# A change to a kernel

A Trainium2 kernel in raw Bass. Each change is traced through the code before it is run; then its result is given, and at the end why.

## The inputs

From the reference program:

~~~python
kernel_name = 'mk_flamingo_gated_d2_seqx_r8_9ca47d'
~~~

The reference program's inputs, by name, type and shape:

~~~text
x: float32 [16, 256, 128]
ctx_768: float32 [16, 1601, 96]
mask_BxS_bf1: bool [16, 256]
mask_BxS2_bf1: bool [16, 1601]
g_xattn: float32 [2]
g_ffn: float32 [2]
L0_xattn_Wq: float32 [128, 128]
L0_xattn_Wk: float32 [96, 128]
L0_xattn_Wv: float32 [96, 128]
L0_xattn_W_film_in: float32 [128, 256]
L0_xattn_b_film_in: float32 [256]
L0_xattn_W_film_out: float32 [128, 256]
L0_xattn_b_film_out: float32 [256]
L0_xattn_g_norm_in: float32 [128]
L0_xattn_b_norm_in: float32 [128]
L0_xattn_g_norm_out: float32 [128]
L0_xattn_b_norm_out: float32 [128]
L0_xattn_g_ffn: float32 [128]
L0_xattn_b_ffn: float32 [128]
L0_xattn_W1: float32 [128, 512]
L0_xattn_b1: float32 [512]
L0_xattn_W2: float32 [512, 128]
L0_xattn_b2: float32 [128]
L0_xattn_log_dt: float32 [128]
L0_xattn_A_re: float32 [128, 64]
L0_xattn_A_im: float32 [128, 64]
L0_xattn_C_re: float32 [128, 64]
L0_xattn_C_im: float32 [128, 64]
L0_xattn_D_skip: float32 [128]
L0_xattn_mod_gate: float32 []
L0_ffn_wg: float32 [128, 8]
L0_ffn_W: float32 [8, 128, 128]
L0_ffn_b: float32 [8, 128]
L1_xattn_w_q: float32 [128, 128]
L1_xattn_b_q: float32 [128]
L1_xattn_w_k: float32 [96, 128]
L1_xattn_b_k: float32 [128]
L1_xattn_w_v: float32 [96, 128]
L1_xattn_b_v: float32 [128]
L1_xattn_w_o: float32 [128, 128]
L1_xattn_b_o: float32 [128]
L1_ffn_Wg: float32 [128, 8]
L1_ffn_bg: float32 [8]
L1_ffn_W1: float32 [8, 128, 512]
L1_ffn_b1: float32 [8, 512]
L1_ffn_W2: float32 [8, 512, 128]
L1_ffn_b2: float32 [8, 128]
~~~

## The kernel

This version passes the check below. Parts that the changes do not touch are left out, as marked.

~~~python
from contextlib import ExitStack
import numpy as np
import concourse.bass as bass
from concourse import mybir
F32 = mybir.dt.float32
BF16 = mybir.dt.bfloat16
U8 = mybir.dt.uint8
U32 = mybir.dt.uint32
I32 = mybir.dt.int32
ALU = mybir.AluOpType
ACT = mybir.ActivationFunctionType
AX = mybir.AxisListType
P = 128
B, S, D = 16, 256, 128
T = B * S // P
QT = S // P
NK, C = 1601, 96
KT = -(-NK // P)
TAIL = NK - (KT - 1) * P
H0, DH0, TOPK = 4, 32, 32
NST, L = 64, S
H1, DH1 = 16, 8
E = 8
CAP = B * S // E
HID = 4 * D
SLOTS = T + E - 1
ROW = 2 * D + 4
EPS = 1e-5
BIG = 1e30
GONE = -3e38
GT = 4
NG = T // GT
PICK = 51
PIECES = [(c, min(PICK, NK - c)) for c in range(0, NK, PICK)]
# ... lines 35 to 41 left out
class Steps:
    def __init__(self, eng, sem):
        self.eng, self.sem, self.n = eng, sem, 0
    def add(self, ins):
        ins.then_inc(self.sem, 1)
        self.n += 1
        return ins
# ... lines 49 to 51 left out
    def link(self, ins):
        self.add(ins)
        self.after()
        return ins
    def restart(self):
        self.after()
        self.eng.sem_clear(self.sem)
        self.n = 0
def setup_phase(nc, a, k):
    with ExitStack() as ctx:
        def sb(name, shape, dt=F32):
            return ctx.enter_context(nc.sbuf_tensor(name, shape, dt))
        sems = []
        def sem(name):
            sems.append(ctx.enter_context(nc.semaphore(name)))
            return sems[-1]
# ... lines 68 to 96 left out
        modg = sb("modg", [P, 1])
# ... lines 98 to 104 stand in the diff
        dt_done, args_done, sins_done, mags_done = sem("dt_done"), sem("args_done"), sem("sins_done"), sem("mags_done")
# ... lines 106 to 113 left out
        def _(sp):
            for dst, src in ((wq[:, :], a["L0_xattn_Wq"]), (wk[:, :], a["L0_xattn_Wk"]), (wv[:, :], a["L0_xattn_Wv"]),
# ... lines 116 to 118 left out
                sp.dma_start(dst, src).then_inc(in_w, 16)
            for n, name in enumerate(("A_re", "A_im", "C_re", "C_im")):
                for c in range(2):
                    sp.dma_start(par_d[:, n, c, :], a["L0_xattn_" + name]).then_inc(in_par, 16)
            sp.dma_start(X[:, :, :], a["x"].rearrange("b (h p) d -> p (b h) d", p=P)).then_inc(in_x, 16)
# ... lines 124 to 140 left out
        def _(pool):
            g = nc.gpsimd
            st = Steps(pool, pool_step)
            for dst, name in ((gin, "L0_xattn_g_norm_in"), (bin_, "L0_xattn_b_norm_in"), (dt_b, "L0_xattn_log_dt")):
                pool.dma_start(dst[:, :], a[name].partition_broadcast(P)).then_inc(in_row, 16)
            pool.dma_start(modg[:, :], a["L0_xattn_mod_gate"].partition_broadcast(P)).then_inc(in_row, 16)
            for i, name in enumerate(("g_xattn", "g_ffn")):
                pool.dma_start(gates[:, 2 * i:2 * i + 2], a[name].partition_broadcast(P)).then_inc(in_row, 16)
            pool.dma_start(dskip[:, :], a["L0_xattn_D_skip"].unsqueeze(1)).then_inc(in_row, 16)
            for i, name in enumerate(("in", "out")):
                pool.dma_start(k.WVF[C:C + 1, 2 * D * i:2 * D * i + 2 * D],
                               a["L0_xattn_b_film_" + name].unsqueeze(0)).then_inc(in_row, 16)
# ... lines 153 to 345 left out
        with nc.Block() as clearing:
            @clearing.gpsimd
            def _(pool):
                for used in sems:
                    pool.sem_clear(used)
def attention0_phase(nc, a, k):
    NS = QT * H0
# ... lines 353 to 360 stand in the diff
        xT = sb("xT", [P, S])
        qT = [sb(f"qT{i}", [C + 1, H0, S]) for i in range(2)]
        sc = [sb(f"sc{i}", [P, NK]) for i in range(4)]
        pr = [sb(f"pr{i}", [P, NK]) for i in range(NS)]
        prT = sb("prT", [P, KT, P])
        diag = [sb(f"diag{i}", [P, P]) for i in range(NS)]
        top = sb("top", [P, 4, TOPK])
# ... lines 368 to 376 stand in the diff
        uT = sb("uT", [C + 1, P])
        fs = sb("fs", [P, 4 * D])
        kf = sb("kf", [P, NK])
        kpart = sb("kpart", [P, NK], BF16)
# ... lines 381 to 385 left out
        dps = ctx.enter_context(nc.psum_tensor("dps", [P, 512], F32))
        X0, XF, ident = k.X0, k.XF, k.ident
        ctx_in = [sem(f"ctx_in{i}") for i in range(2)]
# ... lines 389 to 401 stand in the diff
        PER = 17
        def prep_jobs(b, what):
            n = {"ctx": 4, "x": 1, "q": 2, "k": 4, "v": 4}[what]
            if first_batch(b):
                lo = {"ctx": 0, "x": 4, "q": 5, "k": 10, "v": 18}[what]
                return lo, lo + n
            lo = {"ctx": -3, "x": -11, "q": -10, "k": 9, "v": 18}[what]
            if isinstance(b, int) and b == 1 and what in ("x", "q"):
                lo += 1
            if isinstance(b, int) and b == B - 1:
                lo -= {"k": 3, "v": 7}.get(what, 0)
            return PER * b + lo, PER * b + lo + n
        def film_job(tile, b, last=False):
            return PER * b + ((10 if last else 13) if tile else 5)
# ... lines 416 to 422 stand in the diff
            step(0, 0, 1, True, False)
# ... lines 424 to 428 left out
        def _(sp):
            def load(b, par):
# ... lines 431 to 439 left out
                sp.dma_start(ctxT[par][C:C + 1, :], k.maskrow[bass.ds(b, 1), :]).then_inc(ctx_in[par], 16)
            def step(b, par, visit, first, last):
                if not last:
                    load(b + 1, 1 - par)
                for n in range(3):
                    sp.wait_ge(kparts_ready, 3 * b + n + 1)
                    sp.dma_start(k.keys[bass.ds(b, 1), n, :, :].rearrange("o p c -> (o p) c"),
                                 kpart[:, :]).then_inc(kparts_saved, 16)
                sp.wait_ge(misc_out, prep_jobs(b, "v")[1])
                sp.dma_start(k.values[bass.ds(b, 1), :, :].rearrange("o p c -> (o p) c"),
                             vs[:, :, :].rearrange("p n d -> p (n d)")).then_inc(vs_saved, 16)
# ... lines 451 to 453 left out
            sp.wait_ge(kparts_saved, 16 * 3 * B)
            sp.wait_ge(vs_saved, 16 * B)
        @block.gpsimd
        def _(pool):
# ... lines 458 to 467 left out
            def copy_x(b, par):
                st.link(g.tensor_copy(xn[par][:, :, :], X0[:, bass.ds(b * QT, QT), :]))
                pool.sem_inc(xn_ready, 1)
            def make_diag(b, s, first):
                pool.wait_ge(rden_ready, NS * b + s + 1)
# ... lines 473 to 479 stand in the diff
                st.link(g.tensor_tensor(x, x, fs[:, 0:D], ALU.mult))
                st.link(g.tensor_tensor(x, x, fs[:, D:2 * D], ALU.add))
# ... lines 482 to 513 stand in the diff
                film(T - QT + n, LAST_FILMS + n)
            pool.wait_ge(film_saved, 16 * T)
        @block.tensor
        def _(pe):
            t = nc.tensor
            def misc_job(job):
                if not (isinstance(job, int) and job == 0):
                    pe.wait_ge(misc_out, job)
# ... lines 522 to 556 left out
            def scores_of(b, par, s, j):
                if s == 0:
                    pe.wait_ge(misc_out, prep_jobs(b, "q" if first_batch(b) else "ctx")[1])
                if not (isinstance(j, int) and j == 0):
                    pe.wait_ge(scores_out, j)
                q = qT[par][:, s % H0, (s // H0) * P:(s // H0) * P + P]
                for c, n in CHUNKS:
                    ins = t.matmul(scores[:, c:c + n], q, ctxT[par][0:C + 1, c:c + n], start=True, stop=True)
# ... lines 565 to 571 stand in the diff
                for g in groups:
                    if not (isinstance(tile, int) and tile == 0 and g < 2):
                        pe.wait_ge(tps_out, TPG * tile + g - 1)
                    for kt in range(4 * g, min(4 * g + 4, KT)):
                        for h in range(H0):
                            ins = t.matmul(tps[g % 2][0:kn(kt), (kt % 4) * P:(kt % 4) * P + P],
                                           pr[s0 + h][:, kt * P:kt * P + kn(kt)], diag[s0 + h][:, :],
                                           start=(h == 0), stop=(h == H0 - 1))
                    ins.then_inc(tps_ready, 1)
            def times_ctx(tile, par):
                pe.wait_ge(tps_out, TPG * tile + TPG)
# ... lines 583 to 588 left out
                misc_job(job)
                t.matmul(misc[:, :], uT[:, :], k.WVF[:, :], start=True, stop=True).then_inc(misc_ready, 1)
# ... lines 591 to 597 stand in the diff
            prep_queries(0, 0)
            scores_of(0, 0, 0, 0)
            scores_of(0, 0, 1, 1)
            def step(b, par, visit, first, last):
                for s in range(NS):
                    if not (first and s == 0):
                        count_doubts((s - 1) % NS, NS * b + s - 1)
                    if s < NS - 2:
                        scores_of(b, par, s + 2, NS * b + s + 2)
                    elif not last:
                        scores_of(b + 1, 1 - par, s + 2 - NS, NS * b + s + 2)
# ... lines 609 to 634 left out
        def _(act):
            s_ = nc.scalar
            def misc_job(job):
                act.wait_ge(misc_ready, job + 1)
            def prep_ctx(b, par, groups):
                for g in groups:
                    c, n = CHUNKS[g]
                    misc_job(prep_jobs(b, "ctx")[0] + g)
                    s_.copy(ctxT[par][0:C, c:c + n], misc[0:C, 0:n]).then_inc(misc_out, 1)
            def prep_queries(b, par):
                job = prep_jobs(b, "x")[0]
                misc_job(job)
                s_.copy(xT[:, :], misc[:, 0:S]).then_inc(misc_out, 1)
                for g in range(2):
                    misc_job(job + 1 + g)
                    s_.copy(qT[par][0:C, 2 * g:2 * g + 2, :].rearrange("p h q -> p (h q)"),
                            misc[0:C, :]).then_inc(misc_out, 1)
            def prep_keys(b, groups):
                if groups[0] == 0 and not first_batch(b):
                    act.wait_ge(kparts_ready, 3 * b)
                for g in groups:
                    c, n = CHUNKS[g]
                    misc_job(prep_jobs(b, "k")[0] + g)
                    s_.activation(kf[:, c:c + n], misc[:, 0:n], ACT.Identity, bias=k.bk1[:, 0:1]).then_inc(misc_out, 1)
            def prep_values(b, groups):
                if groups[0] == 0 and not first_batch(b):
                    act.wait_ge(vs_saved, 16 * b)
                for g in groups:
                    misc_job(prep_jobs(b, "v")[0] + g)
                    n = min(4, KT - 4 * g)
                    rows_ = P if g < 3 else TAIL
                    s_.copy(vs[0:rows_, 4 * g:4 * g + n, :].rearrange("p n d -> p (n d)"),
                            misc[0:rows_, 0:n * P]).then_inc(misc_out, 1)
# ... lines 668 to 682 stand in the diff
                if groups[0] == 0 and not (isinstance(tile, int) and tile == 0):
                    act.wait_ge(ups_ready, tile)
                for g in groups:
                    act.wait_ge(tps_ready, TPG * tile + g + 1)
                    n = min(4, KT - 4 * g)
                    rows_ = P if g < 3 else TAIL
                    s_.copy(prT[0:rows_, 4 * g:4 * g + n, :].rearrange("p n q -> p (n q)"),
                            tps[g % 2][0:rows_, 0:n * P]).then_inc(tps_out, 1)
            def context_out(tile):
                act.wait_ge(ups_ready, tile + 1)
                if not (isinstance(tile, int) and tile == 0):
                    act.wait_ge(film_used, tile)
                s_.copy(uT[0:C, :], ups[0:C, 0:P]).then_inc(ups_out, 1)
            def film(tile, job):
                misc_job(job)
                if not (isinstance(tile, int) and tile == 0):
                    act.wait_ge(film_saved, 16 * tile)
                s_.copy(fs[:, :], misc[:, :]).then_inc(misc_out, 1)
# ... lines 701 to 704 left out
            def step(b, par, visit, first, last):
                for s in range(NS):
# ... lines 707 to 713 stand in the diff
                        probs_out(QT * b - 1, GROUPS[s])
                    if s == 3 and not first:
                        context_out(QT * b - 1)
                    if s - H0 in GROUPS:
                        probs_out(QT * b, GROUPS[s - H0])
                    if s == 7:
                        context_out(QT * b)
                    if s in (0, 4) and not first:
                        film(QT * b - (QT if s == 0 else 1), film_job(s // H0, b, last))
# ... lines 723 to 727 left out
                        prep_values(b, HALVES[s - 6])
# ... lines 729 to 736 stand in the diff
                    context_out(T - 1)
                film(T - QT + n, LAST_FILMS + n)
        @block.vector
# ... lines 740 to 769 stand in the diff
                    yield
            def step(b, par, visit, first, last):
# ... lines 772 to 776 left out
                for s in range(NS):
                    j = NS * b + s
                    if last and s == NS - 1:
                        ahead = iter(())
                    else:
                        dve.wait_ge(scores_out, j + 2)
                        dve.sem_inc(slot_begun, 1)
                        ahead = pieces_of(s + 1)
                    def link(ins):
                        st.add(ins)
                        done = st.n
                        for _ in range(2):
                            next(ahead, None)
# ... lines 790 to 823 stand in the diff
        toep = [ctx.enter_context(nc.sbuf_tensor(f"toep{i}", [P, CH, L], F32)) for i in range(2)]
        xc = [ctx.enter_context(nc.sbuf_tensor(f"xc{i}", [P, QT, CH, B], F32)) for i in range(2)]
        cv = [ctx.enter_context(nc.psum_tensor(f"cv{i}", [P, QT * CH * B], F32)) for i in range(2)]
        toep_in = [ctx.enter_context(nc.semaphore(f"toep_in{i}")) for i in range(2)]
        xc_ready, conv_done, conv_out, film_in, pool_passed = (
            ctx.enter_context(nc.semaphore(n)) for n in ("xc_ready", "conv_done", "conv_out", "film_in", "xc_passed"))
        XF, Y = k.XF, k.Y
        taps = bass.AP(k.kernpad.tensor, 1, [[1, P], [3 * P, D], [1, L]])
        flip = ctx.enter_context(nc.sbuf_tensor("flip", [P, P], F32))
        flip_ready, flipped, flip_out, flip_step = (ctx.enter_context(nc.semaphore(n)) for n in
# ... lines 834 to 844 left out
        def _(sp):
            def step(c, par, i, first):
                if not first:
                    sp.wait_ge(conv_done, c - 1)
                sp.dma_start(toep[par][:, :, :], taps[:, bass.ds(c * CH, CH), :]).then_inc(toep_in[par], 16)
# ... lines 850 to 853 left out
        def _(pool):
# ... lines 855 to 860 left out
            def step(c, par, i, first):
                if not first:
                    pool.wait_ge(conv_done, c - 1)
# ... lines 864 to 869 stand in the diff
            for g in range(NG):
# ... lines 871 to 888 left out
        def _(act):
            for g in range(NG):
                act.wait_ge(flipped, g + 1)
                nc.scalar.copy(group(XF, g).rearrange("p j d -> p (j d)"), cv[g % 2][:, :]).then_inc(flip_out, 1)
# ... lines 893 to 897 left out
class GroupNorm:
    def __init__(self, nc, ctx, name):
# ... lines 900 to 904 left out
        self.var_ready = ctx.enter_context(nc.semaphore(name + "_var_ready"))
        self.rstd_ready = ctx.enter_context(nc.semaphore(name + "_rstd_ready"))
# ... lines 907 to 933 left out
def ffn0_phase(nc, a, k):
    with ExitStack() as ctx:
        def sb(name, shape, dt=F32):
            return ctx.enter_context(nc.sbuf_tensor(name, shape, dt))
        def sem(name):
            return ctx.enter_context(nc.semaphore(name))
# ... lines 940 to 945 left out
        tp = ctx.enter_context(nc.psum_tensor("f_tp", [P, 512], F32))
        hp = [ctx.enter_context(nc.psum_tensor(f"f_hp{i}", [P, 512], F32)) for i in range(2)]
        op = [ctx.enter_context(nc.psum_tensor(f"f_op{i}", [P, GT, D], F32)) for i in range(2)]
        X, X0, Y, FO, ident = k.X, k.X0, k.Y, k.FO, k.ident
        n_in, n_out = GroupNorm(nc, ctx, "n_in"), GroupNorm(nc, ctx, "n_out")
        rows_in, hn_ready, tp_ready, hT_ready = sem("rows_in"), sem("hn_ready"), sem("tp_ready"), sem("hT_ready")
        hid_ready, gelu_done, out_ready, out_read, dve_step = (sem("hid_ready"), sem("gelu_done"), sem("out_ready"),
# ... lines 953 to 1033 left out
def mixture0_phase(nc, a, k):
    with ExitStack() as ctx:
        def sb(name, shape, dt=F32):
            return ctx.enter_context(nc.sbuf_tensor(name, shape, dt))
        def sem(name):
            return ctx.enter_context(nc.semaphore(name))
        def ps(name, shape):
            return ctx.enter_context(nc.psum_tensor(name, shape, F32))
# ... lines 1042 to 1049 left out
        prior = [sb(f"m_prior{i}", [P, GT + 1, E], BF16) for i in range(2)]
# ... lines 1051 to 1053 left out
        before, all1 = sb("m_before", [P, P], BF16), sb("m_all1", [P, P], BF16)
        tp, small = ps("m_tp", [P, 512]), ps("m_small", [P, 512])
        wp, bp = ps("m_wp", [P, 512]), ps("m_bp", [P, GT, D])
        ep = [ps(f"m_ep{i}", [P, 4, D]) for i in range(4)]
        X, ident = k.X, k.ident
# ... lines 1059 to 1061 left out
        centred, exp_done, oh_ready, loc_ready, wt_ready, wp_ready, wtT_ready, bias_ready = (
            sem("m_centred"), sem("m_exp_done"), sem("m_oh_ready"), sem("m_loc_ready"), sem("m_wt_ready"),
            sem("m_wp_ready"), sem("m_wtT_ready"), sem("m_bias_ready"))
        exp_ready, exp_read, group_done, dve_step = (sem("m_experts_ready"), sem("m_experts_read"), sem("m_group_done"),
# ... lines 1066 to 1142 left out
        def _(pe):
# ... lines 1144 to 1152 left out
            def bias(g, par, started):
# ... lines 1154 to 1186 left out
        def _(act):
            def bias(g):
# ... lines 1189 to 1201 left out
def queries_phase(nc, a, k):
    with ExitStack() as ctx:
        def sb(name, shape, dt=F32):
            return ctx.enter_context(nc.sbuf_tensor(name, shape, dt))
        def sem(name):
            return ctx.enter_context(nc.semaphore(name))
# ... lines 1208 to 1211 left out
        tp = [ctx.enter_context(nc.psum_tensor(f"q_tp{i}", [P, 512], F32)) for i in range(2)]
        qp = [ctx.enter_context(nc.psum_tensor(f"q_qp{i}", [P, 512], F32)) for i in range(2)]
        X, ident = k.X, k.ident
# ... lines 1215 to 1217 left out
        parts_ready, dve_step = sem("q_parts_ready"), sem("q_dve_step")
# ... lines 1219 to 1257 left out
        def _(act):
            def step(g, par, first):
# ... lines 1260 to 1262 left out
                nc.scalar.activation(qf[par][:, :], qp[par][:, :], ACT.Identity, bias=k.bq1[:, 0:1],
                                     scale=DH1 ** -0.5).then_inc(qf_ready, 1)
# ... lines 1265 to 1275 left out
def attention1_phase(nc, a, k):
# ... lines 1277 to 1279 left out
    HG = H1 // 4
# ... lines 1281 to 1286 left out
    with ExitStack() as ctx:
        def sb(name, shape, dt=F32):
            return ctx.enter_context(nc.sbuf_tensor(name, shape, dt))
        def sem(name):
            return ctx.enter_context(nc.semaphore(name))
# ... lines 1292 to 1308 left out
        X, ident = k.X, k.ident
# ... lines 1310 to 1315 left out
        pe_passed, pool_passed, ks_ready = sem("a_pe_passed"), sem("a_pool_passed"), sem("ks_ready")
        ao_ready, aoT_ready, dve_step, pool_step = sem("ao_ready"), sem("aoT_ready"), sem("a_dve_step"), sem("a_pool_step")
# ... lines 1318 to 1332 left out
        def walk(eng, do):
            count = [0]
# ... lines 1335 to 1340 left out
            def batch(b, par, visits, first, follow):
                count[0] = 0
                for g in range(HG):
                    mg = (g + 1) % HG
                    ahead = 1 if g < HG - 1 else 2
# ... lines 1346 to 1427 left out
        def _(sp):
            kall = k.keys.rearrange("b n (pr o d) c -> b o n d pr c", o=2, d=DH1)
            qall = k.queries.rearrange("n (pr o d) c -> o n d pr c", o=2, d=DH1)
            def load(b, par, g, started):
                if started:
                    sp.wait_ge(pv_done, KT * (HG * (b - 2) + g + 1))
                pr = slice(2 * g, 2 * g + 2)
# ... lines 1435 to 1565 left out
        def _(dve):
# ... lines 1567 to 1574 left out
            def maxima(b, par, visit, h, q, c, opens, job, buf):
                dve.wait_ge(work_ready, job + 1)
                both = buf[:, :].rearrange("p (i w) -> p i w", i=2)[:, :, 0:WIN]
                v.tensor_reduce(mx4[:, q, h:h + 2, c], both, AX.X, ALU.max).then_inc(work_read, 1)
                maxima.last = job
            def split_maxima(b):
                dve.wait_ge(work_read, maxima.last + 1)
                st.link(v.tensor_reduce(mneg[:, :, :], mx4[:, :, :, :], AX.X, ALU.max, negate=True))
                rest = mneg[:, :, :].rearrange("p q (h o) -> p q o h", o=2)
# ... lines 1584 to 1608 left out
            def output(b, job, buf):
                dve.wait_ge(work_ready, job + 1)
                x = X[:, bass.ds(QT * b, QT), :].rearrange("p q d -> p (q d)")
# ... lines 1612 to 1614 left out
            do.maxima, do.guard, do.split_maxima = maxima, guard, split_maxima
            do.result, do.turn, do.output = result, turn, output
# ... lines 1617 to 1623 stand in the diff
        def sem(name):
            return ctx.enter_context(nc.semaphore(name))
        def ps(name, shape=(P, 512)):
            return ctx.enter_context(nc.psum_tensor(name, list(shape), F32))
# ... lines 1628 to 1645 left out
        before, all1 = sb("e_before", [P, P], BF16), sb("e_all1", [P, P], BF16)
# ... lines 1647 to 1660 left out
        tp = [ps(f"e_tp{i}") for i in range(2)]
# ... lines 1662 to 1664 left out
        X, ident = k.X, k.ident
# ... lines 1666 to 1674 left out
        x_in = [sem(f"e_x_in{i}") for i in range(XB)]
        xt_ready, xT_ready, h_ready, hr_ready = sem("e_xt_ready"), sem("e_xT_ready"), sem("e_h_ready"), sem("e_hr_ready")
        ht_ready, hrT_ready, y_ready, o_ready = (sem("e_ht_ready"), sem("e_hrT_ready"), sem("e_y_ready"),
                                                 sem("e_o_ready"))
# ... lines 1679 to 1686 stand in the diff
                sp.dma_start(dst, src).then_inc(bias_in, 16)
# ... lines 1688 to 1698 left out
            sp.dma_start(b2p[:, :, :], k.b2p).then_inc(halves_in, 16)
# ... lines 1700 to 1706 stand in the diff
            g_ = nc.gpsimd
# ... lines 1708 to 1711 left out
            st.add(g_.iota(slots[:, :], [[1, SLOTS]], base=0, channel_multiplier=0, allow_small_or_imprecise_dtypes=True))
# ... lines 1713 to 1715 left out
            st.add(g_.affine_select(out=before[:, :], in_=all1[:, :], compare_op=ALU.is_gt, fill=0.0, base=0,
# ... lines 1717 to 1729 left out
            for whole, parts in ((b1, b1h), (b2, b2h)):
                for n in range(3):
                    st.link(g_.tensor_copy(parts[n][:, :], whole[:, :]))
                    if n < 2:
                        st.link(g_.tensor_tensor(whole[:, :], whole[:, :], parts[n][:, :], ALU.subtract))
# ... lines 1735 to 1737 left out
            for j in range(T):
                g_.indirect_dma_start(out=k.sorted[:, :], out_offset=bass.IndirectOffsetOnAxis(posi[:, j:j + 1], 0),
# ... lines 1740 to 1753 stand in the diff
            st = Steps(dve, dve_step)
            for j in range(T):
                st.add(v.bn_stats(stats[:, j, :], X[:, j, :]))
# ... lines 1757 to 1800 left out
            st.link(v.tensor_tensor(past[:, :, :], over(slots[:, :], E), rows(ends[:, :], SLOTS), ALU.is_ge))
            st.link(v.tensor_reduce(who[:, :], past[:, :, :], AX.X, ALU.add))
# ... lines 1803 to 1808 left out
                v.tensor_copy(hrT[s % 2][:, :, :], ht[s % 2][:, :, :]).then_inc(hrT_ready, 1)
# ... lines 1810 to 1820 stand in the diff
            finish(SLOTS - 1)
        @block.tensor
        def _(pe):
            t = nc.tensor
            pe.wait_ge(w_in, 16 * 4)
            def begin(g):
# ... lines 1827 to 1829 left out
                for j in range(GT):
                    ins = t.transpose(tp[g % 2][:, j * P:j * P + P], R[:, GT * g + j, 0:D], ident[:, :])
# ... lines 1832 to 1850 left out
                     ).then_inc(loc_ready, 1)
# ... lines 1852 to 1858 stand in the diff
            def first(s, e):
# ... lines 1860 to 1862 left out
                t.matmul(hp[s % 2][:, :], xT[s % 2][:, :], w1[:, bass.ds(e, 1), :].rearrange("p o h -> p (o h)"),
                         start=True, stop=False)
                t.matmul(hp[s % 2][:, :], one3[:, :], b1p[:, bass.ds(e, 1), :].rearrange("p o h -> p (o h)"),
# ... lines 1866 to 1898 left out
        def _(act):
            s_ = nc.scalar
            for g in range(NG):
# ... lines 1902 to 1904 left out
                s_.copy(hT[g % 2][:, :], tp[g % 2][:, :]).then_inc(hT_ready, 1)
            def turned(s):
# ... lines 1907 to 1909 left out
                s_.copy(xT[s % 2][:, :], tp[s % 2][:, 0:P]).then_inc(xT_ready, 1)
            turned(0)
            turned(1)
            for s in range(SLOTS):
# ... lines 1914 to 1916 left out
                s_.activation(hr[s % 2][:, :], hp[s % 2][:, :], ACT.Relu).then_inc(hr_ready, 1)
                if s + 2 < SLOTS:
# ... lines 1919 to 1921 left out
def flamingo_kernel(nc, a, out):
    with ExitStack() as ctx:
        k = Kept()
        ctx.enter_context(nc.allow_non_contiguous_dma(reason="hidden biases, a few KB, laid out by channel"))
        def sb(name, shape, dt=F32):
            return ctx.enter_context(nc.sbuf_tensor(name, shape, dt))
# ... lines 1928 to 1933 stand in the diff
        k.mhalf = sb("mhalf", [P, T])
# ... lines 1935 to 1946 left out
        with ExitStack() as layer0:
            def sb0(name, shape, dt=F32):
                return layer0.enter_context(nc.sbuf_tensor(name, shape, dt))
# ... lines 1950 to 1962 left out
            with ExitStack() as attn0:
                def sba(name, shape, dt=F32):
                    return attn0.enter_context(nc.sbuf_tensor(name, shape, dt))
                k.X0 = sba("X0", [P, T, D])
                k.XF = sba("XF", [P, T, D])
                with ExitStack() as folded:
                    def sbf(name, shape, dt=F32):
                        return folded.enter_context(nc.sbuf_tensor(name, shape, dt))
# ... lines 1971 to 2003 left out
~~~

## The check

Each version is built for the chip and then run in the instruction-level simulator with its race detector on. The run must end, and the outputs must be finite and agree with the reference within bounds. A version can fail by a data race, a semaphore race, a deadlock, NaN or inf, wrong values, a read of memory that it has not written, or a refusal by the build. The simulator fills memory that was never written with NaN and refuses most reads of bytes that still belong to an earlier tile.

## Change 1, to the kernel above

~~~diff
--- before.py
+++ after.py
@@ -98,7 +98,7 @@
         gin, bin_ = sb("gin", [P, D]), sb("bin", [P, D])
         ps = [ctx.enter_context(nc.psum_tensor(f"ps_s{i}", [P, 512], F32)) for i in range(8)]
         X, X0, XF, ident = k.X, k.X0, k.XF, k.ident
-        in_w, in_par, in_x, in_row = sem("in_w"), sem("in_par"), sem("in_x"), sem("in_row")
+        in_w, in_par, in_x, in_row = sem("in_w"), sem("in_par"), sem("in_x"), k.in_row
         in_mask, in_g = sem("in_mask"), sem("in_g")
         consts, pool_step, dve_step = sem("consts"), sem("pool_step"), sem("dve_step")
         tr_done, tr_out, wfold, table_k = sem("tr_done"), sem("tr_out"), sem("wfold"), sem("table_k")
@@ -353,8 +353,10 @@
     with ExitStack() as ctx:
         def sb(name, shape, dt=F32):
             return ctx.enter_context(nc.sbuf_tensor(name, shape, dt))
+        k.used = []
         def sem(name):
-            return ctx.enter_context(nc.semaphore(name))
+            k.used.append(ctx.enter_context(nc.semaphore(name)))
+            return k.used[-1]
         ctxn = [sb(f"ctxn{i}", [P, KT, C]) for i in range(2)]
         ctxT = [sb(f"ctxT{i}", [C + 2, NK]) for i in range(2)]
         xn = [sb(f"xn{i}", [P, QT, D]) for i in range(2)]
@@ -368,9 +370,10 @@
         etop = sb("etop", [P, 2, TOPK])
         cand = [sb(f"cand{i}", [P, len(PIECES), 8]) for i in range(2)]
         cleft = sb("cleft", [P, len(PIECES), 8])
-        rest = sb("rest", [P, 2])
+        count = sb("count", [P, 2])
         doubt = sb("doubt", [P, 2])
-        doubts = sb("doubts", [1, 1], mybir.dt.int32)
+        doubts = sb("doubts", [1, 2], I32)
+        cut, cutoff = sb("cut", [P, NS]), sb("cutoff", [P, NS])
         onecol = sb("onecol", [P, 1])
         negm, den = sb("negm", [P, NS]), sb("den", [P, NS])
         rden = sb("rden", [P, NS])
@@ -389,13 +392,14 @@
         ready, xn_ready = sem("ready"), sem("xn_ready")
         scores_ready, scores_out = sem("scores_ready"), sem("scores_out")
         misc_ready, misc_out = sem("misc_ready"), sem("misc_out")
-        negm_ready, exp_done, top_ready, den_done, pr_ready = (sem("negm_ready"), sem("exp_done"), sem("top_ready"),
-                                                               sem("den_done"), sem("pr_ready"))
+        thr_ready, cut_ready, below_ready, kept_ready = sem("thr_ready"), sem("cut_ready"), sem("below_ready"), sem("kept_ready")
+        settled, exp_done, den_done = sem("settled"), sem("exp_done"), sem("den_done")
         rden_ready, diag_ready = sem("rden_ready"), sem("diag_ready")
         tps_ready, tps_out, ups_ready, ups_out = sem("tps_ready"), sem("tps_out"), sem("ups_ready"), sem("ups_out")
-        film_used, film_saved, kparts_ready, kparts_saved, vs_saved = (sem("film_used"), sem("film_saved"), sem("kparts_ready"),
+        film_used, film_saved, kparts_ready, kparts_saved, vs_saved = (sem("film_used"), k.film_saved, sem("kparts_ready"),
                                                            sem("kparts_saved"), sem("vs_saved"))
-        doubt_ready, doubts_ready, general_step = sem("doubt_ready"), sem("doubts_ready"), sem("general_step")
+        doubt_ready, doubts_ready, doubts_out, general_step = (sem("doubt_ready"), sem("doubts_ready"), sem("doubts_out"),
+                                                               sem("general_step"))
         slot_begun, pool_passed = sem("slot_begun"), sem("pool_passed")
         dve_step, pool_step = sem("dve_step"), sem("pool_step")
         block = ctx.enter_context(nc.Block())
@@ -416,7 +420,8 @@
         LAST_FILMS = PER * (B - 1) + 15
         TPG = 4
         HALVES = ((0, 1), (2, 3))
-        GROUPS = {1: (0,), 2: (1, 2), 3: (3,)}
+        GROUPS = {2: (0, 1), 3: (2, 3)}
+        STEEP, LIMIT = 2.0 ** 80, 2.0 ** 46
         def first_batch(b):
             return isinstance(b, int) and b == 0
         def walk(eng, step):
@@ -473,7 +478,20 @@
                 if not first and s < NS - 2:
                     pool.wait_ge(tps_ready, TPG * (QT * (b - 1) + s // H0 + 1))
                 pool.sem_inc(pool_passed, 1)
+                st.link(g.tensor_tensor(rden[:, s:s + 1], rden[:, s:s + 1], k.tmask[:, bass.ds(QT * b + s // H0, 1)],
+                                        ALU.mult))
                 g.tensor_scalar(diag[s][:, :], ident[:, :], rden[:, s:s + 1], None, ALU.mult).then_inc(diag_ready, 1)
+            def cut_of(s, j):
+                pool.wait_ge(thr_ready, j + 1)
+                pool.sem_inc(pool_passed, 1)
+                c = cut[:, s:s + 1]
+                st.link(g.tensor_scalar(c, top[:, s % 4, TOPK - 1:TOPK], LIMIT, -LIMIT, ALU.min, ALU.max))
+                st.add(g.tensor_scalar(cutoff[:, s:s + 1], c, STEEP, 0.0, ALU.mult, ALU.add))
+                st.link(g.tensor_scalar(negm[:, s:s + 1], top[:, s % 4, 0:1], -1.0, 0.0, ALU.mult, ALU.add))
+                pool.sem_inc(cut_ready, 1)
+            def keep_of(s, j):
+                pool.wait_ge(below_ready, j + 1)
+                g.tensor_tensor(pr[s][:, :], sc[s % 4][:, :], pr[s][:, :], ALU.subtract).then_inc(kept_ready, 1)
             def film(t, job):
                 pool.wait_ge(misc_out, job + 1)
                 x = XF[:, bass.ds(t, 1), :].rearrange("p o d -> p (o d)")
@@ -482,32 +500,39 @@
                 pool.dma_start(k.film_out[bass.ds(t, 1), :, :].rearrange("o p d -> (o p) d"), fs[:, 2 * D:4 * D]
                                ).then_inc(film_saved, 16)
                 pool.sem_inc(film_used, 1)
-            def split_keys(b):
-                pool.wait_ge(misc_out, prep_jobs(b, "k")[1])
-                for n in range(3):
+            def split_keys(b, s):
+                if s == 3:
+                    pool.wait_ge(misc_out, prep_jobs(b, "k")[1])
+                n = (s - 3) // 2
+                if s % 2:
                     if n or not first_batch(b):
                         pool.wait_ge(kparts_saved, 48 * b + 16 * n)
                     pool.sem_inc(pool_passed, 1)
                     st.link(g.tensor_copy(kpart[:, :], kf[:, :]))
                     pool.sem_inc(kparts_ready, 1)
-                    if n < 2:
-                        st.link(g.tensor_tensor(kf[:, :], kf[:, :], kpart[:, :], ALU.subtract))
+                else:
+                    st.link(g.tensor_tensor(kf[:, :], kf[:, :], kpart[:, :], ALU.subtract))
             copy_x(0, 0)
             st.restart()
             def step(b, par, visit, first, last):
                 for s in range(NS):
                     if s == 0 and not last:
                         copy_x(b + 1, 1 - par)
+                    j = NS * b + s
+                    if not (first and s == 0):
+                        keep_of((s - 1) % NS, j - 1)
+                    cut_of(s, j)
                     if not (first and s < 2):
                         make_diag(b if s >= 2 else b - 1, (s - 2) % NS, first)
                     if s == 0 and not first:
                         film(QT * (b - 1), film_job(0, b))
-                    if s == 3:
-                        split_keys(b)
+                    if s >= 3:
+                        split_keys(b, s)
                     if s == 4 and not first:
                         film(QT * b - 1, film_job(1, b, last))
                 st.restart()
             walk(pool, step)
+            keep_of(NS - 1, NS * B - 1)
             for s in (NS - 2, NS - 1):
                 make_diag(B - 1, s, False)
             for n in range(QT):
@@ -565,7 +590,7 @@
                 ins.then_inc(scores_ready, 1)
             def transpose_probs(tile, s0, jobs, groups):
                 if groups[0] == 0:
-                    pe.wait_ge(pr_ready, jobs)
+                    pe.wait_ge(exp_done, jobs)
                     pe.wait_ge(diag_ready, jobs)
                     if not (isinstance(tile, int) and tile == 0):
                         pe.wait_ge(ups_out, tile)
@@ -591,7 +616,7 @@
             def count_doubts(s, j):
                 pe.wait_ge(doubt_ready, j + 1)
                 if not isinstance(j, int) or j > 0:
-                    pe.wait_ge(pr_ready, j)
+                    pe.wait_ge(doubts_out, j)
                 t.matmul(dps[0:1, 0:1], doubt[:, s % 2:s % 2 + 1], onecol[:, :], start=True, stop=True).then_inc(doubts_ready, 1)
             pe.wait_ge(ready, 1)
             prep_ctx(0, 0, 1, range(4))
@@ -668,15 +693,22 @@
             def scores_out_of(s, j):
                 act.wait_ge(scores_ready, j + 1)
                 if not isinstance(j, int) or j >= 4:
-                    act.wait_ge(pr_ready, j - 3)
+                    act.wait_ge(settled, j - 3)
+                    act.wait_ge(kept_ready, j - 3)
                 s_.copy(sc[s % 4][:, :], scores[:, 0:NK]).then_inc(scores_out, 1)
-            def exp_of(b, s, j, first):
-                act.wait_ge(negm_ready, j + 1)
-                if not first:
-                    act.wait_ge(tps_ready, TPG * (QT * (b - 1) + s // H0 + 1))
-                s_.activation(pr[s][:, :], sc[s % 4][:, :], ACT.Exp, bias=negm[:, s:s + 1]).then_inc(exp_done, 1)
+            def below_of(s, j):
+                act.wait_ge(cut_ready, j + 1)
+                s_.activation(pr[s][:, :], sc[s % 4][:, :], ACT.Relu, bias=cutoff[:, s:s + 1], scale=-STEEP
+                              ).then_inc(below_ready, 1)
+            def exp_of(s, j):
+                act.wait_ge(kept_ready, j + 1)
+                act.wait_ge(settled, j + 1)
+                s_.activation(pr[s][:, :], pr[s][:, :], ACT.Exp, bias=negm[:, s:s + 1]).then_inc(exp_done, 1)
+            def doubts_of(s, j):
+                act.wait_ge(doubts_ready, j + 1)
+                s_.copy(doubts[0:1, s % 2:s % 2 + 1], dps[0:1, 0:1]).then_inc(doubts_out, 1)
             def denominator(s, j):
-                act.wait_ge(top_ready, j + 1)
+                act.wait_ge(settled, j + 1)
                 s_.activation(etop[:, s % 2, :], top[:, s % 4, :], ACT.Exp, bias=negm[:, s:s + 1],
                               accum_out=den[:, s:s + 1]).then_inc(den_done, 1)
             def probs_out(tile, groups):
@@ -707,7 +739,11 @@
                     j = NS * b + s
                     if not (first and s < 2):
                         denominator((s - 2) % NS, j - 2)
-                    exp_of(b, s, j, first)
+                    if not (first and s == 0):
+                        doubts_of((s - 1) % NS, j - 1)
+                        below_of((s - 1) % NS, j - 1)
+                    if not (first and s < 2):
+                        exp_of((s - 2) % NS, j - 2)
                     if not (last and s >= NS - 2):
                         scores_out_of(s + 2, j + 2)
                     if s in GROUPS and not first:
@@ -729,8 +765,11 @@
                     if s in (4, 5) and not last:
                         prep_ctx(b + 1, 1 - par, HALVES[s - 4])
             walk(act, step)
+            doubts_of(NS - 1, NS * B - 1)
+            below_of(NS - 1, NS * B - 1)
             for s in (NS - 2, NS - 1):
                 denominator(s, NS * (B - 1) + s)
+                exp_of(s, NS * (B - 1) + s)
             for n in range(QT):
                 if n:
                     probs_out(T - 1, range(TPG))
@@ -740,30 +779,27 @@
         def _(dve):
             v = nc.vector
             st = Steps(dve, dve_step)
-            def weight(b, s, j):
+            def weight(s, j):
                 dve.wait_ge(den_done, j + 1)
-                st.link(v.reciprocal(rden[:, s:s + 1], den[:, s:s + 1]))
-                st.link(v.tensor_tensor(rden[:, s:s + 1], rden[:, s:s + 1],
-                                        k.tmask[:, bass.ds(QT * b + s // H0, 1)], ALU.mult))
-                dve.sem_inc(rden_ready, 1)
-            def select_all(s):
+                v.reciprocal(rden[:, s:s + 1], den[:, s:s + 1]).then_inc(rden_ready, 1)
+            def select_all(s, j):
                 every = Steps(dve, general_step)
-                x, tp = sc[s % 4][:, :], top[:, s % 4, :]
+                x, tp, kept = sc[s % 4][:, :], top[:, s % 4, :], pr[s][:, :]
+                dve.wait_ge(kept_ready, j + 1)
+                every.link(v.tensor_copy(kept, x))
                 for r in range(TOPK // 8):
                     every.link(v.max(tp[:, 8 * r:8 * r + 8], x))
                     every.link(v.match_replace(x, tp[:, 8 * r:8 * r + 8], x, GONE))
-                every.link(v.scalar_tensor_tensor(out=pr[s][:, :], in0=x, scalar=-2e38, in1=pr[s][:, :],
-                                                  op0=ALU.is_le, op1=ALU.mult))
+                every.link(v.tensor_scalar(x, x, -2e38, -BIG, ALU.is_gt, ALU.mult))
+                every.link(v.tensor_tensor(kept, kept, x, ALU.add))
                 every.restart()
             def settle(s, j):
-                dve.wait_ge(doubts_ready, j + 1)
+                dve.wait_ge(doubts_out, j + 1)
                 dve.sem_inc(slot_begun, 1)
-                st.link(v.tensor_copy(doubts[:, :], dps[0:1, 0:1]))
-                n = dve.value_load(doubts[0:1, 0:1], min_val=0, max_val=P)
-                with dve.If(n > 0):
-                    select_all(s)
-                dve.sem_inc(top_ready, 1)
-                dve.sem_inc(pr_ready, 1)
+                n = dve.value_load(doubts[0:1, s % 2:s % 2 + 1], min_val=0, max_val=P * len(PIECES) * 9)
+                with dve.If(n > P * TOPK):
+                    select_all(s, j)
+                dve.sem_inc(settled, 1)
             def pieces_of(s):
                 for n, (c, w) in enumerate(PIECES):
                     st.add(v.max(cand[s % 2][:, n, :], sc[s % 4][:, c:c + w]))
@@ -790,34 +826,33 @@
                         dve.wait_ge(dve_step, done)
                     tp = top[:, s % 4, :]
                     x, y = (t[:, :, :].rearrange("p n e -> p (n e)") for t in (cand[s % 2], cleft))
+                    done = st.n
+                    for _ in range(2):
+                        next(ahead, None)
+                    if done:
+                        dve.wait_ge(dve_step, done)
                     for r in range(TOPK // 8):
                         link(v.max(tp[:, 8 * r:8 * r + 8], x))
-                        if r == 0:
-                            link(v.tensor_scalar(negm[:, s:s + 1], tp[:, 0:1], -1.0, None, ALU.mult))
-                            dve.sem_inc(negm_ready, 1)
-                            if not (first and s < 2):
-                                weight(b if s >= 2 else b - 1, (s - 2) % NS, j - 2)
-                        link(v.match_replace(y, tp[:, 8 * r:8 * r + 8], x, GONE))
-                        x = y
-                    st.add(v.tensor_reduce(rest[:, 0:1], cand[s % 2][:, :, 7], AX.X, ALU.max))
-                    link(v.tensor_reduce(rest[:, 1:2], y, AX.X, ALU.max))
-                    d = doubt[:, s % 2:s % 2 + 1]
-                    link(v.tensor_reduce(d, rest[:, :], AX.X, ALU.max))
-                    link(v.tensor_scalar(d, d, tp[:, TOPK - 1:TOPK], None, ALU.is_ge))
+                        if r < TOPK // 8 - 1:
+                            link(v.match_replace(y, tp[:, 8 * r:8 * r + 8], x, GONE))
+                            x = y
+                    dve.sem_inc(thr_ready, 1)
+                    c, x = count[:, s % 2:s % 2 + 1], cand[s % 2][:, :, :].rearrange("p n e -> p (n e)")
+                    link(v.tensor_scalar(y, x, tp[:, TOPK - 1:TOPK], 0.0, ALU.is_ge, ALU.add, accum_out=c))
+                    link(v.tensor_scalar(y[:, 0:len(PIECES)], cand[s % 2][:, :, 7], tp[:, TOPK - 1:TOPK], c, ALU.is_ge,
+                                         ALU.add, accum_out=doubt[:, s % 2:s % 2 + 1]))
                     dve.sem_inc(doubt_ready, 1)
                     for _ in ahead:
                         pass
+                    if not (first and s < 2):
+                        weight((s - 2) % NS, j - 2)
                     if not (first and s == 0):
                         settle((s - 1) % NS, j - 1)
-                    dve.wait_ge(exp_done, j + 1)
-                    dve.sem_inc(slot_begun, 1)
-                    st.link(v.scalar_tensor_tensor(out=pr[s][:, :], in0=sc[s % 4][:, :], scalar=tp[:, TOPK - 1:TOPK],
-                                                   in1=pr[s][:, :], op0=ALU.is_ge, op1=ALU.mult))
                 st.restart()
             walk(dve, step)
             settle(NS - 1, NS * B - 1)
             for s in (NS - 2, NS - 1):
-                weight(B - 1, s, NS * (B - 1) + s)
+                weight(s, NS * (B - 1) + s)
 def conv_phase(nc, a, k):
     CH = 16
     with ExitStack() as ctx:
@@ -864,6 +899,8 @@
                 pool.sem_inc(pool_passed, 1)
                 nc.gpsimd.tensor_copy(xc[par][:, :, :, :], by_channel(XF, c)).then_inc(xc_ready, 1)
             walk(pool, step)
+            for used in k.used:
+                pool.sem_clear(used)
         @block.tensor
         def _(pe):
             pe.wait_ge(flip_ready, 1)
@@ -1617,7 +1654,7 @@
             do.batch_end = st.restart
             walk(dve, do)
 def mixture1_phase(nc, a, k):
-    XB, OB = 4, 4
+    XB, OB = 8, 4
     with ExitStack() as ctx:
         def sb(name, shape, dt=F32):
             return ctx.enter_context(nc.sbuf_tensor(name, shape, dt))
@@ -1679,8 +1716,8 @@
         stored = [sem(f"e_stored{i}") for i in range(OB)]
         dve_step, pool_step = sem("e_dve_step"), sem("e_pool_step")
         block = ctx.enter_context(nc.Block())
-        def loads(s):
-            return 16 * (s // XB + 1)
+        def nth(s, n):
+            return 16 * (s // n + 1)
         @block.sync
         def _(sp):
             for dst, src in ((b1[:, :], a["L1_ffn_b1"]), (b2[:, :], a["L1_ffn_b2"])):
@@ -1700,7 +1737,7 @@
             sp.wait_ge(sorted_in, 16 * T)
             for s in range(SLOTS):
                 if s >= XB:
-                    sp.wait_ge(stored[s % OB], loads(s - XB))
+                    sp.wait_ge(stored[s % OB], nth(s - XB, OB))
                 sp.dma_start(xs[s % XB][:, :], k.sorted[s * P:s * P + P, :]).then_inc(x_in[s % XB], 16)
         @block.gpsimd
         def _(pool):
@@ -1740,14 +1777,14 @@
                                       in_=R[:, j, :], in_offset=None).then_inc(sorted_in, 16)
             out = k.out.rearrange("b s d -> (b s) d")
             for s in range(SLOTS):
-                pool.wait_ge(x_in[s % XB], loads(s))
+                pool.wait_ge(x_in[s % XB], nth(s, XB))
                 pool.wait_ge(o_ready, s + 1)
                 g_.indirect_dma_start(out=out, out_offset=bass.IndirectOffsetOnAxis(
                                           xs[s % XB][:, 2 * D:2 * D + 1].bitcast(U32), 0),
                                       in_=ob[s % OB][:, :], in_offset=None, bounds_check=B * S - 1, oob_is_err=False
                                       ).then_inc(stored[s % OB], 16)
             for i in range(OB):
-                pool.wait_ge(stored[i], loads(SLOTS - OB + (i - SLOTS) % OB))
+                pool.wait_ge(stored[i], nth(SLOTS - OB + (i - SLOTS) % OB, OB))
         @block.vector
         def _(dve):
             v = nc.vector
@@ -1810,11 +1847,11 @@
             def finish(s):
                 dve.wait_ge(y_ready, s + 1)
                 if s >= OB:
-                    dve.wait_ge(stored[s % OB], loads(s - OB))
+                    dve.wait_ge(stored[s % OB], nth(s - OB, OB))
                 v.scalar_tensor_tensor(out=ob[s % OB][:, :], in0=yp[s % 2][:, 0:D], scalar=k.TG[:, 3:4],
                                        in1=xs[s % XB][:, D:2 * D], op0=ALU.mult, op1=ALU.add).then_inc(o_ready, 1)
             for s in range(SLOTS):
-                dve.wait_ge(x_in[s % XB], loads(s))
+                dve.wait_ge(x_in[s % XB], nth(s, XB))
                 turned(s)
                 if s:
                     finish(s - 1)
@@ -1852,7 +1889,7 @@
             pe.wait_ge(halves_in, 32)
             pe.wait_ge(who_ready, 1)
             def turn_in(s):
-                pe.wait_ge(x_in[s % XB], loads(s))
+                pe.wait_ge(x_in[s % XB], nth(s, XB))
                 if s >= 2:
                     pe.wait_ge(xT_ready, s - 1)
                 t.transpose(tp[s % 2][:, 0:P], xs[s % XB][:, 0:D], ident[:, :]).then_inc(xt_ready, 1)
@@ -1928,6 +1965,7 @@
         def dram(name, shape, dt=F32):
             return nc.dram_tensor(name, shape, dt, kind="Internal").ap()
         k.out = out
+        k.in_row, k.film_saved = ctx.enter_context(nc.semaphore("in_row")), ctx.enter_context(nc.semaphore("film_saved"))
         k.X = sb("X", [P, T, D])
         k.ident = sb("ident", [P, P])
         k.ones = sb("ones", [1, P])
~~~

### Trace

1. Hunks in order.
- Setup: `in_row` becomes `k.in_row` and leaves `sems`.
- attention0 `sem`: names are collected in `k.used`. `rest` becomes `count`, `doubts` becomes [1,2] I32, and `cut`, `cutoff` [P,8] are new.
- Semaphores: thr/cut/below/kept_ready, settled and doubts_out replace negm/top/pr_ready. `film_saved` comes from `k`.
- `GROUPS` becomes slots 2 and 3, two groups each. STEEP and LIMIT are new.
- Pool: the tmask product, `cut_of`, `keep_of`, and `split_keys` spread over s=3..7.
- PE: waits on exp_done and doubts_out.
- ACT: `below_of`, in-place `exp_of`, `doubts_of`.
- DVE: counting by `accum_out`, a new `settle` and `select_all`.
- conv: Pool clears `k.used`.
- mixture1: XB=8 and `nth`.
- Kernel: two outer semaphores.

2. Semaphore clears. Could the clear in conv hit numbers that conv itself now owns? attention0's names are released before conv allocates. Before the change nothing printed cleared them, and conv's `sp.wait_ge(conv_done, c - 1)` needs a zero start, so immediate reuse of dirty numbers would already have broken the passing code. Allocator lines are not printed. attention0's last DMAs are awaited (`kparts_saved, 16 * 3 * B`, `vs_saved`, `film_saved`) and its Block has ended before conv. `in_row` and `film_saved` stay outside both clear lists under their own names. Nothing printed shows a clash.

3. Slot cycle, job j.
- DVE slot j waits `scores_out, j + 2`, gives thr_ready j+1 and doubt_ready j+1, then `weight` (den_done j-1) and `settle` (doubts_out j).
- Pool slot j: `keep_of(j-1)` needs below_ready j; `cut_of(j)` needs thr_ready j+1.
- ACT slot j: denominator(j-2) needs settled j-1; doubts_of(j-1) needs doubts_ready j; below_of(j-1) needs cut_ready j; exp_of(j-2) needs kept_ready and settled j-1; then scores j+2 go out.
- PE slot j: count_doubts(j-1) needs doubt_ready j.

Trip j=5: DVE needs scores_out 7, which ACT gives in slot 4 after settled 3 and kept_ready 3, from DVE and Pool slot 3. DVE's settle(4) needs doubts_out 5 from ACT slot 5, whose first wait is settled 4, from DVE slot 4. If `select_all(4)` runs, it needs kept_ready 5: Pool slot 5, from below_ready 5 in ACT slot 5, from cut_ready 5 in Pool slot 4. No loop among these.

4. Ends. Job 0: `not (first and s == 0)` skips keep, doubts and below; scores_out 2 comes from the start. Job 127: DVE has no ahead, settles 126, leaves the walk and settles 127. ACT's tail runs doubts_of(7) and below_of(7) first, so doubts_out 128 precedes its waits for settled 127 and 128. Pool's tail runs keep_of(7) before the last diagonals. The PE tail counting job 127 is left out and unchanged. The end drains.

5. `exp_of` lost its `tps_ready` wait, and `below_of` now writes `pr[s]` first. Can PE still be reading last batch's pr? Tile 0 (s 0..3) was evacuated by ACT `probs_out` in slots 6 and 7 of the previous batch, each group after `act.wait_ge(tps_ready, TPG * tile + g + 1)`. Tile 1 (s 4..7) is evacuated in slots 2 and 3; below_of(4) runs in slot 5. ACT itself has therefore waited for every reader before either rewrite, and Pool and DVE write pr only behind below_ready and kept_ready.

6. `GROUPS` shift. At slot 2, PE needs exp_done and diag_ready for the previous batch's s=7. exp_of(7) falls in ACT slot 1 and make_diag(7) in Pool slot 1. For tile 0 at s=6, job 3 is exponentiated and diagonalised in slot 5. Slot 3's groups reuse tps[0] and tps[1] after tps_out from slot 2. The callers in PE's step are left out.

7. sc and top reuse. Scores j overwrite sc of j-4 after `settled, j - 3` and `kept_ready, j - 3`; the pieces of j-4 were read in DVE slot j-5 and awaited through `dve.wait_ge(dve_step, done)` in slot j-4. top of j is rewritten in DVE slot j+4, behind scores_out j+6; ACT sends that in slot j+3, after denominator(j) in slot j+2 and after kept_ready j+2, which lies behind cut_of(j). negm for denominator(j) is covered because ACT waited cut_ready j+1 in slot j+1. These hold.

8. dps, doubts and doubt. PE overwrites dps after `doubts_out, j`. ACT rewrites a doubts column two jobs later, after settled covers its value_load. DVE rewrites a doubt column after settle(j-2) saw doubts_out j-1. Each column has its completed reader.

9. `split_keys`: s=3 copies n=0, s=4 subtracts, 5 copies n=1, 6 subtracts, 7 copies n=2; the index (s-3)//2 gives 0,0,1,1,2. Could Pool at s=3 block ACT before the k jobs? keep_of(2) and cut_of(3) precede the wait, so ACT may run through slot 4's below_of(3). Film job 13 at s=4 follows k jobs 9..12, so they are due by then. kf is rewritten only after `kparts_ready, 3 * b`. Closed.

10. Arithmetic of the cut. The limit 2^46 times 2^80 is 2^126, finite. For sc=thr, the Trainium skill's page on ScalarE gives the affine as one fused multiply-add, so Relu gives exactly 0; below thr the gap times 2^80 drives exp to 0. Would a key masked near -1e30 overflow? 1.2e24 times 1e30 gives inf, sc minus inf is -inf, and the skill's ScalarE page lists -Inf to 0 for exp. No inf minus inf arises if sc is finite. The maskrow values are left out. The outputs stay finite; whether an intermediate inf would be flagged is not shown.

11. Counting. There are 32 pieces (31*51=1581, plus 20). count is the candidates at or above thr, at least 32. The second instruction has c as its second scalar. If c were added per element, each row would give 32*32 or more, always above 4096/128. If op1 is the reduction and the second scalar its seed, a row gives 32 plus the full pieces: the sum is 4096 = P*TOPK without doubt, and at most 128*(256+32)=36864 = `P * len(PIECES) * 9`. Both printed bounds fit the seeded reading exactly. The Trainium skill does not say which applies. `select_all` keeps exactly 32: taken entries become GONE and add 0, others add -1e30.

12. Weight. Pool multiplies rden by tmask with a link before the diagonal. DVE's next reciprocal into that column is eight jobs later, behind den_done, after ACT waited tps_ready from PE matmuls that needed diag_ready. Ordered.

13. mixture1. Load s=8 reuses xs[0] after stored[0] reaches nth(0,4)=16. Store 4 on the same semaphore cannot start before finish(4) waited for that 16, so counts do not mix. Load 38 waits stored[2] for nth(30,4)=128. x_in uses nth(s,8). Four added buffers are about 4 KiB; the total cannot be formed.

14. Weighing. The riskiest new access is `below_of` writing pr without its old wait; `probs_out`'s tps_ready wait on ACT closes it. Left open are the accumulator seed, whose two bounds agree, and an inf for masked keys, which exp removes. No failure follows from the printed lines; the forecast is a pass.

Verdict before the run: it passes the check (chance of passing: 77 in 100).

### Result

The version passed the check.

## Why change 1 passed

A near version failed with a data race:

~~~text
RaceCondition: Single-core race (core 0)
READ(cand1) without proper synchronization with prior op WRITE(cand1) which is DVE instruction #133, but this READ is only synchronized with DVE instructions through #132.
Prior Instruction I-3554 : DVE Max out=[dt.float32@cand1_set+112:[[256, 128], [1, 8]]] in=[dt.float32@sc1_set+714:[[1601, 128], [1, 51]]]  update:S[dve_step]++1
Current Instruction I-3576 : DVE Max out=[dt.float32@top_set+32:[[128, 128], [1, 8]]] in=[dt.float32@cand1_set:[[256, 128], [1, 256]]]  update:S[dve_step]++1
~~~

From that version to this one (the hunks that bear on the fault; 4 others are left out):

~~~diff
--- before.py
+++ after.py
@@ -823,4 +827,9 @@
                     tp = top[:, s % 4, :]
                     x, y = (t[:, :, :].rearrange("p n e -> p (n e)") for t in (cand[s % 2], cleft))
+                    done = st.n
+                    for _ in range(2):
+                        next(ahead, None)
+                    if done:
+                        dve.wait_ge(dve_step, done)
                     for r in range(TOPK // 8):
                         link(v.max(tp[:, 8 * r:8 * r + 8], x))
~~~

The easiest place to break is the start of a DVE slot. The first `link(v.max(tp[:, 8 * r:8 * r + 8], x))` reads all 256 candidates of `cand[s % 2]`, whose last pieces the previous slot issued after the count its last wait covers, two inside the last `link` and the rest through `for _ in ahead`, with only `st.add`, which increments but does not wait.

This version takes `done = st.n`, issues two pieces of the next job, then runs `dve.wait_ge(dve_step, done)`. All candidates of the current job are then complete before the read.

The near version lacks those lines. Its message names I-3554, a `Max` writing `cand1` at +112 as DVE instruction #133, and I-3576, a `Max` reading all of `cand1`, synchronized only through #132.

The old kernel had no such lines either. There the end of each slot held `st.link(v.scalar_tensor_tensor(out=pr[s][:, :]...`, a link issued after the pieces; this change removes it from the slot's end. `if done:` skips the wait only at a zero count; `st.restart()` runs `self.after()` before zeroing, though the lines of `after` are left out. The skill's VectorE page supports the rule: a DRAIN does not make a same-engine read after write safe.

On a chip. No chip run of this version is shown, and a pass in the simulator leaves that open.

The trace in hindsight. The forecast was right, but no step decided the risk the near version shows. Step 3 followed cross-engine counts only, and step 7 took sc and top. Step 7 quotes `dve.wait_ge(dve_step, done)`, but only for the pieces' reads of sc; whether their writes to `cand` are complete before the slot's first read was never tested. Step 14 ranks "`below_of` writing pr without its old wait" as riskiest; the near version's race is on `cand1`, covered by the `done` wait. Step 1 omits that added wait. Steps 2, 10 and 11 rested on left-out lines or a guess: the allocator, the maskrow values, the seed. The pass settles for the simulator that the clears do not clash and no flagged inf arises. It does not by itself show every count exact, since a count that is too high but still within the `max_val` of `value_load` would only send the job through `select_all`, which also keeps the top 32.

To carry over. When a change removes a linked instruction from the end of a DVE loop slot, check which earlier same-engine writes its wait had also completed, and that the next slot's first read still waits for them.
